# A change to a kernel

A Trainium2 kernel in raw Bass for eight cores. Each change is traced through the code before it is run; then its result is given, and at the end why.

## The inputs

From the reference program:

~~~python
kernel_name = 'mk_seq_preln_d1_jaxref_1024_773b11'
def setup_inputs(seed: int = 0):
    np.random.seed(seed)
    _w = jnp.asarray
    def _L0_attn_setup():
        import jax, jax.numpy as jnp
        import numpy as np
        key = jax.random.key(seed)
        ks = jax.random.split(key, 5)
        B, T, D = (4, 4096, 1024)
        x = jax.random.normal(ks[0], (B, T, D), dtype=jnp.float32)
        Wqkv = jax.random.normal(ks[1], (D, 3 * D), dtype=jnp.float32) * D ** (-0.5)
        bqkv = jax.random.normal(ks[2], (3 * D,), dtype=jnp.float32) * 0.02
        Wout = jax.random.normal(ks[3], (D, D), dtype=jnp.float32) * D ** (-0.5)
        bout = jax.random.normal(ks[4], (D,), dtype=jnp.float32) * 0.02
        return {'x': x, 'Wqkv': Wqkv, 'bqkv': bqkv, 'Wout': Wout, 'bout': bout}
    _L0_attn_in = _L0_attn_setup()
    def _L0_ffn_setup():
        import jax, jax.numpy as jnp
        import numpy as np
        LN_EPS = 1e-05
        def layer_norm(x, g, b):
            mu = jnp.mean(x, axis=-1, keepdims=True)
            var = jnp.mean(jnp.square(x - mu), axis=-1, keepdims=True)
            return (x - mu) * jax.lax.rsqrt(var + LN_EPS) * g + b
        def ternary_quant(w):
            scale = 1.0 / jnp.clip(jnp.mean(jnp.abs(w)), 1e-05)
            wq = jnp.clip(jnp.round(w * scale), -1.0, 1.0) / scale
            return w + jax.lax.stop_gradient(wq - w)
        key = jax.random.key(seed)
        ks = jax.random.split(key, 3)
        dim, hidden = (1024, 4096)
        B, S = (8, 1024)
        x = jax.random.normal(ks[0], (B, S, dim), dtype=jnp.float32)
        w1 = jax.random.normal(ks[1], (hidden, dim), dtype=jnp.float32) * 0.02
        w2 = jax.random.normal(ks[2], (dim, hidden), dtype=jnp.float32) * 0.02
        return {'x': x, 'ln1_g': jnp.ones((dim,), jnp.float32), 'ln1_b': jnp.zeros((dim,), jnp.float32), 'w1': w1, 'b1': jnp.zeros((hidden,), jnp.float32), 'ln2_g': jnp.ones((hidden,), jnp.float32), 'ln2_b': jnp.zeros((hidden,), jnp.float32), 'w2': w2, 'b2': jnp.zeros((dim,), jnp.float32)}
    _L0_ffn_in = _L0_ffn_setup()
    _d = {
        "L0_attn_x": _L0_attn_in["x"],
        "L0_attn_Wqkv": _L0_attn_in["Wqkv"],
        "L0_attn_bqkv": _L0_attn_in["bqkv"],
        "L0_attn_Wout": _L0_attn_in["Wout"],
        "L0_attn_bout": _L0_attn_in["bout"],
        "L0_ffn_ln1_g": _L0_ffn_in["ln1_g"],
        "L0_ffn_ln1_b": _L0_ffn_in["ln1_b"],
        "L0_ffn_w1": _L0_ffn_in["w1"],
        "L0_ffn_b1": _L0_ffn_in["b1"],
        "L0_ffn_ln2_g": _L0_ffn_in["ln2_g"],
        "L0_ffn_ln2_b": _L0_ffn_in["ln2_b"],
        "L0_ffn_w2": _L0_ffn_in["w2"],
        "L0_ffn_b2": _L0_ffn_in["b2"],
    }
    _x0 = _d["L0_attn_x"]
    _d["L0_attn_x"] = jax.random.normal(jax.random.fold_in(jax.random.key(seed), 1), (8, 4096, 1024), dtype=_x0.dtype)
    del _x0
    return _d
~~~

## The kernel

This version passes the check below. Parts that the changes do not touch are left out, as marked.

~~~python
import numpy as np
import ml_dtypes
from contextlib import ExitStack
from itertools import islice
import concourse.bass as bass
import concourse.mybir as mybir
from concourse.bass_utils import run_bass_kernel_spmd
F32 = mybir.dt.float32
BF16 = mybir.dt.bfloat16
FP8 = mybir.dt.float8e4
I8 = mybir.dt.int8
AF = mybir.ActivationFunctionType
ALU = mybir.AluOpType
AX = mybir.AxisListType
D = 1024
H = 4096
E3 = 3 * D
EPS = 1e-5
C_BQ = 0
C_G1 = 8
C_B1L = 16
# ... lines 22 to 24 left out
N_COLS = 120
# ... lines 26 to 33 left out
    def inc(self, inst, k=1):
        inst.then_inc(self.h, k)
        self.n += k
        return inst
def build_program(T):
    NT = T // 128
    NG = NT // 4
    nc = bass.Bass("TRN2", target_bir_lowering=False)
    x_d = nc.dram_tensor("x", [T, D], F32, kind="ExternalInput").ap()
    wqkv_d = nc.dram_tensor("wqkv", [D, E3], F32, kind="ExternalInput").ap()
    wout_d = nc.dram_tensor("wout", [D, D], F32, kind="ExternalInput").ap()
    w1t_d = nc.dram_tensor("w1t", [D, H], F32, kind="ExternalInput").ap()
    w2t_d = nc.dram_tensor("w2t", [H, D], F32, kind="ExternalInput").ap()
    cols_d = nc.dram_tensor("cols", [128, N_COLS], F32, kind="ExternalInput").ap()
    bkv_d = nc.dram_tensor("bkv", [1, 2 * D], F32, kind="ExternalInput").ap()
    bout_d = nc.dram_tensor("bout", [1, D], F32, kind="ExternalInput").ap()
# ... lines 50 to 56 stand in the diff
        sel_np[32 * j:32 * j + 2, 0:128] = 1.0
        sel_np[32 * j + 2:32 * j + 4, 128:256] = 1.0
# ... lines 59 to 62 left out
    with nc.sbuf_tensor("z1T", [128, 8 * T], BF16) as z1T:
        pass
    with nc.sbuf_tensor("hold_z", [128, 4 * T], F32) as hold_z:
# ... lines 66 to 73 left out
    identb = sb("identb", [128, 128], BF16)
    onesf = sb("onesf", [128, 128], F32)
    cols = sb("cols_sb", [128, N_COLS], F32)
    gb4 = sb("gb4", [128, 160], BF16)
    cst = sb("cst", [128, 4], F32)
    wpart = sb("wpart", [128, 64], F32)
    mc = sb("mc", [128, 12], F32)
    kvc = sb("kvc", [128, 16], F32)
    stA = sb("stA", [128, 64], F32)
    kst = sb("kst", [128, 12], F32)
    qst = sb("qst", [128, 16], F32)
    sB = sb("sB", [128, 64], F32)
# ... lines 86 to 92 left out
    with nc.sbuf_tensor("kb4", [128, 4 * D], F32) as kb4:
        pass
    wq = sbA("wq", [128, 8 * D], BF16)
    with nc.sbuf_tensor("hold_o", [128, 3 * D], F32) as hold_o:
# ... lines 97 to 99 left out
    xr = sbA("xr", [128, 4 * D], F32)
    with nc.sbuf_tensor("brow", [1, 2 * D], F32) as brow:
# ... lines 102 to 116 left out
    wst2 = sbB("wst2", [128, 3 * 512], F32)
# ... lines 118 to 122 left out
    z1 = sbB("z1", [128, 2 * D], BF16)
# ... lines 124 to 132 left out
    x2r = sbC("x2r", [128, 4 * D], F32)
# ... lines 134 to 136 left out
    h4r = sbC("h4r", [128, 4 * 512], BF16)
# ... lines 138 to 143 left out
    tps = p1.enter_context(nc.psum_tensor("tps", [128, D], BF16))
    mis = p1.enter_context(nc.psum_tensor("mis", [128, 512], F32))
    kvps = [p1.enter_context(nc.psum_tensor(f"kvps{i}", [128, D], F32)) for i in range(3)]
# ... lines 147 to 151 left out
    with nc.psum_tensor("zt2", [128, 1024], BF16) as zt2:
# ... lines 153 to 158 left out
    with nc.psum_tensor("zt3", [128, 1024], BF16) as zt3:
# ... lines 160 to 163 left out
    y2x = p3.enter_context(nc.psum_tensor("y2x", [128, 512], F32))
    y2p = [p3.enter_context(nc.psum_tensor(f"y2p{i}", [128, D], F32)) for i in range(2)]
    p3.close()
    y1p = [y1p0, y1p1]
    def S(name):
# ... lines 169 to 175 stand in the diff
    kwl = [S(f"kwl{i}") for i in range(8)]
    vwl = [S(f"vwl{i}") for i in range(8)]
    wql = S("wql"); wol = [S(f"wol{i}") for i in range(2)]
    idl = S("idl"); coll = S("coll"); bkl = S("bkl"); bkm = S("bkm"); bkd = S("bkd"); boutl = S("boutl")
    b2l = S("b2l"); sell = S("sell")
    cini = S("cini"); gbd = S("gbd")
    bnd = S("bnd"); lsd = S("lsd"); h1d = S("h1d"); tpd = S("tpd"); hev = S("hev")
    kvm = S("kvm"); kve = S("kve"); knd = S("knd"); pd = S("pd"); acd = S("acd")
# ... lines 184 to 195 stand in the diff
             + [hold_o[:, q * D:(q + 1) * D] for q in range(3)]
             + [hold_z[:, (12 + q) * D:(13 + q) * D] for q in range(4)])
# ... lines 198 to 231 left out
    NH = N1H + 2 * 32
    halves = [list(range(3 * t, min(3 * t + 3, NH))) for t in range(NT)]
    assert 3 * (NT - 2) >= NH
# ... lines 235 to 240 left out
        c, qd = i // 4, i % 4
        return w1q[:, c * H + qd * 1024:c * H + (qd + 1) * 1024]
# ... lines 243 to 249 stand in the diff
            return w1_src(i)[:, hh * 512:(hh + 1) * 512]
        r, hh = (h - N1H) // 2, h % 2
        return w2_src(r)[:, hh * 512:(hh + 1) * 512]
# ... lines 253 to 258 left out
    def xslot(n):
        return xr[:, (n % 4) * D:(n % 4 + 1) * D]
    def x2slot(t):
        return x2r[:, (t % 4) * D:(t % 4 + 1) * D]
    def rows(dram, t):
        return dram[t * 128:(t + 1) * 128, :]
# ... lines 265 to 268 left out
    def qchunk(s, e):
        q4 = qT[:, :].rearrange("p (r k) -> p r k", r=4)
        if s % 2 == 0:
            return q4[:, e // 2, (e % 2) * 512:(e % 2 + 1) * 512]
        o = (e % 2) * 512 + (e // 2) * 128
        return q4[:, :, o:o + 128]
# ... lines 275 to 285 left out
    ZT, ZIN = 2, 3
    def zgroup(slot):
        return z1T[:, slot * 4096:(slot + 1) * 4096]
    def ztile(n):
        zg = zgroup(n // 4).rearrange("p (c t) -> p c t", c=8)
        return zg[:, :, (n % 4) * 128:(n % 4 + 1) * 128]
# ... lines 292 to 299 stand in the diff
    def w2blk(r, hh):
        o = hh * 16384 + r * 512
# ... lines 302 to 305 left out
    def s3d(st):
        return st[:, :].rearrange("p (r t) -> p r t", r=16)
    def left(p, r, u):
# ... lines 309 to 315 left out
        st = {3: s4t, 5: s1t, 6: s2t}[p]
# ... lines 317 to 339 left out
    def rd_of(g, p, u):
        return 14 * (g - 1) + pseq.index((p, u)) + 1
    def out_order(g):
        return [4 * g + i for i in ((0, 1, 2, 3) if g == 0 else (2, 3, 0, 1))]
    stores = [t for g in range(NG) for t in out_order(g)]
    with es, nc.Block() as block:
        @block.sync
# ... lines 347 to 366 stand in the diff
            sy.wait_ge(kwl[6].h, 16)
            load_x(3)
            for j in range(NT):
                sy.wait_ge(h1d.h, j + 1)
                if j < 4:
                    sy.wait_ge((vwl[1], vwl[3], vwl[5], vwl[7])[j].h, 16)
                load_x(j + 4)
                if j == 2:
                    sy.wait_ge(bkm.h, 2)
# ... lines 376 to 406 stand in the diff
        def _(gp):
            for c in range(8):
                kwl[c].inc(gp.dma_start(out=wkv[:, c * 2 * D:c * 2 * D + D],
                                        in_=wqkv_d[c * 128:(c + 1) * 128, D:2 * D]), 16)
            for c in range(8):
                vwl[c].inc(gp.dma_start(out=wkv[:, c * 2 * D + D:(c + 1) * 2 * D],
                                        in_=wqkv_d[c * 128:(c + 1) * 128, 2 * D:3 * D]), 16)
            acd.inc(gp.memset(acc[:, :], 0.0))
            def accumulate(u):
                gp.wait_ge(pd.h, u + 1)
                gp.wait_ge(acd.h, u + 1)
                acd.inc(gp.tensor_tensor(out=acc[:, :], in0=acc[:, :], in1=vbuf(u),
                                         op=ALU.add))
            for j in range(NT):
                if j >= 1:
                    accumulate(j - 1)
                if 22 <= j < 26:
                    gp.wait_ge(wca.h, held_done(j - 22))
# ... lines 425 to 427 left out
                if j == 29:
                    gp.wait_ge(wca.h, held_done(4, 5, 6))
# ... lines 430 to 433 left out
            gp.wait_ge(acd.h, NT + 1)
# ... lines 435 to 437 left out
            def xb(t):
                n = NT + t
                if t == 0:
                    gp.wait_ge(boutl.h, 16)
                gp.wait_ge(xl[n % 4].h, 16 * (n // 4 + 1))
                xbd.inc(gp.tensor_tensor(out=xslot(n), in0=xslot(n), in1=boutb[:, :],
                                         op=ALU.add))
            def norm_add(s, e):
                gp.wait_ge(qrd.h, 8 * s + e + 1)
                b = sq[:, (e % 2) * 512:(e % 2 + 1) * 512]
                if e == 0:
                    if s >= 1:
                        gp.wait_ge(qnm.h, s)
                    nad.inc(gp.tensor_copy(out=nacc[:, :], in_=b))
                else:
                    gp.wait_ge(nad.h, 8 * s + e)
# ... lines 454 to 460 left out
            for t in range(NT):
                s, i = t // 4, t % 4
                if t + 1 < NT:
                    xb(t + 1)
# ... lines 465 to 470 stand in the diff
                    gp.wait_ge(sqd.h, k + 1)
                    a = accq[:, (g % 2) * 512:(g % 2 + 1) * 512]
                    b = sqb[:, (m % 2) * 512:(m % 2 + 1) * 512]
                    if m == 0:
                        if g >= 2:
                            gp.wait_ge(smm.h, g - 1)
                        aqd.inc(gp.tensor_copy(out=a, in_=b))
                    else:
                        gp.wait_ge(aqd.h, k)
                        aqd.inc(gp.tensor_tensor(out=a, in0=a, in1=b, op=ALU.add))
                if g == 0:
                    gp.wait_ge(cbd.h, 2)
                for t in range(4) if g == 0 else ():
                    gp.wait_ge(x2l[t % 4].h, 16 * (t // 4 + 1))
# ... lines 485 to 487 left out
        def _(sc):
# ... lines 489 to 491 left out
            def ln_std(n, tile_scale, tile_bias):
                st = stA[:, (n % 4) * 16:(n % 4 + 1) * 16]
                sc.wait_ge(bnd.h, n + 1)
                lsd.inc(sc.activation(out=st[:, 14:15], in_=st[:, 13:14], func=AF.Sqrt,
                                      scale=tile_scale, bias=tile_bias))
            def wplace(i):
                return wslot(ring_of[i]) if i in ring_of else held_at[wseq[i][1]]
            def load_w(n):
                i = wload[n]
                kind, ch = wseq[i]
                src = w2_src(ch) if kind == "m2" else w1_src(ch)
# ... lines 503 to 506 left out
            def consume(i):
                kind, ch = wseq[i]
# ... lines 509 to 511 left out
                if kind in ("q1", "h1"):
                    r = round_no[i]
                    if r == 0:
                        sc.wait_ge(msc.h, 1)
# ... lines 516 to 521 left out
                else:
                    col = ch if kind == "m1" else 32 + ch
                    junk = wplace(i)
                    if i not in ring_of:
                        junk = jk[:, :]
                        sc.drain()
                    wca.inc(sc.activation(out=junk, in_=wplace(i), func=AF.Abs,
                                          accum_out=wpart[:, col:col + 1]))
                    if i not in ring_of:
                        sc.drain()
# ... lines 532 to 534 left out
            def h1_norm(n):
                st = stA[:, (n % 4) * 16:(n % 4 + 1) * 16]
                sc.wait_ge(rsd.h, n + 1)
                if n >= 2:
                    sc.wait_ge(tpd.h, n - 1)
                h1d.inc(sc.activation(out=h1[:, (n % 2) * D:(n % 2 + 1) * D], in_=xslot(n),
                                      func=AF.Identity, scale=st[:, 15:16],
                                      bias=st[:, 13:14]))
            def k_norm(j):
# ... lines 544 to 547 left out
                sc.drain()
# ... lines 549 to 570 left out
            for j in range(NK, NT):
                if NK < j < NT - 3:
                    ln_std(j + 3, 1.0, cst[:, 0:1])
                k_norm(j)
                if NK < j < NT - 3:
                    h1_norm(j + 3)
# ... lines 577 to 585 stand in the diff
                    sc.wait_ge(q2d.h, h - 1)
                k = 1 if h < N1H else 3
# ... lines 588 to 596 stand in the diff
                src = ps
                if s % 2 == 1:
# ... lines 599 to 606 stand in the diff
                    sc.wait_ge(nad.h, 8 * s + e - 1)
# ... lines 608 to 633 stand in the diff
            for h in range(3):
                load_w2(h)
            for e in range(7):
                q_chunk(0, e)
            for t in range(NT):
                s, i = t // 4, t % 4
                if t == 0:
# ... lines 641 to 667 stand in the diff
                if k >= 2:
                    sc.wait_ge(aqd.h, k - 1)
                sqd.inc(sc.activation(out=sqb[:, (m % 2) * 512:(m % 2 + 1) * 512],
                                      in_=h4r[:, (m % 4) * 512:(m % 4 + 1) * 512],
                                      func=AF.Square))
            def gelu(k):
                m = k % 32
                sc.wait_ge(y1d.h, k + 1)
                if k >= 4:
                    sc.wait_ge(asd.h, k - 3)
                gld.inc(sc.activation(out=h4r[:, (m % 4) * 512:(m % 4 + 1) * 512],
                                      in_=y1p[m % 2][:, :], func=AF.Gelu,
                                      scale=mc[:, 0:1],
                                      bias=cols[:, C_B1F + m:C_B1F + m + 1]))
            sc.wait_ge(atm.h, NT)
# ... lines 683 to 689 stand in the diff
                    if k >= 2:
                        gelu(k)
# ... lines 692 to 705 stand in the diff
        @block.tensor
        def _(te):
            def transposes(j):
# ... lines 709 to 712 left out
                for c in range(8):
                    mm = te.transpose(out=tps[:, c * 128:(c + 1) * 128],
                                      in_=hs[:, c * 128:(c + 1) * 128],
                                      identity=identb[:, :])
                tpd.inc(mm)
            def kv_part(j, v, c):
                ps = kvps[kv_pos[j, v] % 3]
                for hh in range(2):
                    w0 = c * 2 * D + v * D + hh * 512
                    mm = te.matmul(out=ps[:, hh * 512:(hh + 1) * 512],
# ... lines 723 to 726 left out
            def kv_mm(j, v):
# ... lines 728 to 730 left out
                for c in range(8):
                    mm = kv_part(j, v, c)
# ... lines 733 to 739 left out
            def bias_rows(v):
                for k in range(2):
                    o = v * D + k * 512
                    mm = te.matmul(out=kvps[1 + v][:, k * 512:(k + 1) * 512],
# ... lines 744 to 764 left out
            for c in range(8):
                te.wait_ge(vwl[c].h, 16)
                for u in range(NK):
                    if c == 0:
                        te.wait_ge(kve.h, u + 1)
                    mm = kv_part(u, 1, c)
# ... lines 771 to 783 left out
            def q_mm(s, e):
# ... lines 785 to 789 left out
                if k in (8, 9):
                    te.wait_ge(qrd.h, k - 1)
                elif k >= 11:
                    te.wait_ge(qrd.h, k - 2)
                elif k in (6, 7):
                    te.wait_ge(qrd.h, k - 5)
                for c in range(8):
                    mm = te.matmul(out=qpsum(s, e),
# ... lines 798 to 801 left out
            def column_sums(r0, r1):
                if r0 == 0:
                    te.wait_ge(gbd.h, 1)
                    te.wait_ge(qrd.h, 8 * NG)
                for r in range(r0, r1, 4):
                    te.wait_ge(q2d.h, N1H + 2 * r + 8)
                    for hh in range(2):
                        for j in range(4):
                            mm = te.matmul(out=qps[hh][32 * j:32 * j + 32, :],
                                           lhsT=gb4[:, (r + j) * 4:(r + j) * 4 + 32],
                                           rhs=w2blk(r + j, hh),
                                           start=(r == 0), stop=(r == 28),
# ... lines 814 to 833 stand in the diff
                for k in range(4):
                    mm = te.matmul(out=mis[:, 16 + k:17 + k],
                                   lhsT=nacc[:, k * 128:(k + 1) * 128],
                                   rhs=onesf[:, 0:1], start=True, stop=True)
                qnm.inc(mm)
            def attn(s, i):
                t = 4 * s + i
                if t >= 2:
                    te.wait_ge(x2d.h, t - 1)
                if t == 0:
                    te.wait_ge(qrd.h, 6)
                for c in range(8):
                    if t == 0:
# ... lines 847 to 853 stand in the diff
                                       rhs=wout[:, c * D + hh * 512:c * D + (hh + 1) * 512],
                                       start=(c == 0), stop=(c == 7))
                atm.inc(mm)
# ... lines 857 to 859 left out
            te.wait_ge(msc.h, 2)
            for e in range(8):
                mm = te.matmul(out=mis[:, 8 + e:9 + e], lhsT=acc[:, e * 128:(e + 1) * 128],
                               rhs=onesf[:, 0:1], start=True, stop=True)
            kvf.inc(mm)
            q_mm(0, 6)
            q_mm(0, 7)
# ... lines 867 to 873 stand in the diff
                    if i == 0:
                        query_norms(s)
                    q_mm(s + 1, 2 * i + 1)
                elif i == 0:
                    column_sums(0, 4)
# ... lines 879 to 891 stand in the diff
                    te.wait_ge(rwd.h, 2)
                if k >= 2:
                    te.wait_ge(gld.h, k - 1)
                for c in range(8):
                    mm = te.matmul(out=y1p[m % 2][:, :],
                                   lhsT=w1q[:, c * H + m * 128:c * H + (m + 1) * 128],
                                   rhs=zmoving(ZT, c),
                                   start=(c == 0), stop=(c == 7))
                y1d.inc(mm)
            def product(g, p, u):
                if p == 1:
# ... lines 903 to 906 left out
                    te.wait_ge(h4d.h, 32 * g + 16)
                elif p == 2:
                    if g >= 2:
                        te.wait_ge(y2r.h, rd_of(g - 1, 3, u))
                    te.wait_ge(h4d.h, 32 * g + 32)
                elif p == 4 and u == 0:
                    te.wait_ge(asd.h, 32 * g + 32)
# ... lines 914 to 919 left out
                for r in range(16):
                    mm = te.matmul(out=pbank(p, u), lhsT=left(p, r, u), rhs=right(p, r),
# ... lines 922 to 924 left out
            def statistics(g):
                te.wait_ge(aqd.h, 32 * g + 32)
                te.wait_ge(asd.h, 32 * g + 32)
                for i in range(4):
# ... lines 929 to 931 left out
                    mm = te.matmul(out=mis[:, 28 + i:29 + i],
                                   lhsT=accq[:, (g % 2) * 512 + i * 128:(g % 2) * 512 + (i + 1) * 128],
                                   rhs=onesf[:, 0:1], start=True, stop=True)
                smm.inc(mm)
            def y2_mm(g, i):
# ... lines 937 to 941 left out
                for m in range(32):
# ... lines 943 to 949 stand in the diff
                                       rhs=w2blk(m, hh),
                                       start=(m == 0), stop=(m == 31))
                y2d.inc(mm)
            zround = [(1, 1), (2, 1), (4, 1), (6, 1)]
            for g in range(NG):
                for m in range(32):
                    y1_mm(g, m)
                    if g == 0 and m == 8:
                        te.wait_ge(x2d.h, NT)
                        te.wait_ge(sell.h, 16)
                        for part in range(2):
                            for hh in range(2):
                                mm = te.matmul(out=y2p[1 - part][:, hh * 512:(hh + 1) * 512],
# ... lines 963 to 965 left out
                            bcm.inc(mm)
# ... lines 967 to 972 left out
                for p, u in pseq:
                    product(g, p, u)
# ... lines 975 to 981 stand in the diff
            dv.memset(cst[:, 0:1], EPS)
            dv.memset(cst[:, 1:2], EPS * EPS)
            dv.memset(cst[:, 2:3], 0.0)
            cini.inc(dv.drain())
            def stats(n):
                st = stA[:, (n % 4) * 16:(n % 4 + 1) * 16]
                xs = xslot(n)
                dv.bn_stats(out=st[:, 0:6], in_=xs[:, 0:512])
                dv.bn_stats(out=st[:, 6:12], in_=xs[:, 512:1024])
                dv.drain()
                bnd.inc(dv.bn_aggr(out=st[:, 12:14], in_=st[:, 0:12]))
            def rstd(n):
                st = stA[:, (n % 4) * 16:(n % 4 + 1) * 16]
                dv.wait_ge(lsd.h, n + 1)
                dv.reciprocal(out=st[:, 15:16], in_=st[:, 14:15])
                dv.drain()
                rsd.inc(dv.tensor_scalar(out=st[:, 13:14], in0=st[:, 12:13],
                                         scalar1=st[:, 15:16], scalar2=-1.0,
                                         op0=ALU.mult, op1=ALU.mult))
# ... lines 1001 to 1038 left out
            def product(j):
# ... lines 1040 to 1042 left out
                dv.drain()
# ... lines 1044 to 1046 left out
            def means(j):
                for w, at, last in ((0, STEP_M1, m1_last), (1, STEP_M2, m2_last)):
                    if j == at:
                        dv.wait_ge(wca.h, last + 1)
                        mrd.inc(dv.reduce_sum(out=mc[:, 8 + w:9 + w],
                                              in_=wpart[:, 32 * w:32 * w + 32], axis=AX.X))
                    if j == at + 2 or (j == NT and at + 2 == NT):
# ... lines 1054 to 1057 left out
                        dv.drain()
                        msc.inc(dv.reciprocal(out=mc[:, 2 * w + 1:2 * w + 2],
                                              in_=mc[:, 2 * w:2 * w + 1]))
                        dv.drain()
# ... lines 1062 to 1083 left out
            for j in range(NK, NT):
# ... lines 1085 to 1098 left out
                if j == 4:
# ... lines 1100 to 1102 left out
                    for k0, c0 in ((0, C_G2), (2, C_B2L)):
                        src = cols[:, c0:c0 + 32]
                        dv.tensor_copy(out=g3[:, :, k0], in_=src)
                        dv.drain()
                        last = dv.tensor_tensor(out=g3[:, :, k0 + 1], in0=src,
                                                in1=g3[:, :, k0], op=ALU.subtract)
                    gbd.inc(last)
            evac_v(NT - 1)
            product(NT - 1)
            for i in of_step[NT - 1]:
# ... lines 1113 to 1118 stand in the diff
                    dv.wait_ge(kvm.h, 2 * NT)
                q2d.inc(dv.tensor_scalar(out=half_dst(h),
# ... lines 1121 to 1123 left out
            def residual(s, i):
                t = 4 * s + i
                dv.wait_ge(atm.h, t + 1)
                dv.wait_ge(xbd.h, t + 1)
# ... lines 1128 to 1131 left out
                dv.drain()
            def weight_sum(p, q):
# ... lines 1134 to 1137 left out
                last = dv.tensor_tensor(out=out[:, f], in0=in0[:, f], in1=in1[:, f],
                                        saturate=False, op=ALU.subtract)
                if q == 3:
                    td.inc(last)
                    dv.drain()
# ... lines 1143 to 1155 left out
            dv.drain()
# ... lines 1157 to 1162 left out
            dv.drain()
# ... lines 1164 to 1169 left out
            for t in range(NT):
                s, i = t // 4, t % 4
                if i == 0:
# ... lines 1173 to 1177 left out
                    dv.drain()
# ... lines 1179 to 1182 left out
                                               in_=qps[hh][:, :]))
                residual(s, i)
# ... lines 1185 to 1194 stand in the diff
                    weight_sum(5, 1)
            def h4_chunk(g, m):
                k = 32 * g + m
                a = accs[:, (g % 2) * 512:(g % 2 + 1) * 512]
                hr = h4r[:, (m % 4) * 512:(m % 4 + 1) * 512]
                dv.wait_ge(gld.h, k + 1)
                if m == 0 and g >= 1:
                    dv.wait_ge(y2d.h, y2_done(g - 1))
                h4d.inc(dv.tensor_scalar(out=h4T[:, m * 512:(m + 1) * 512], in0=hr,
                                         scalar1=cols[:, C_G2 + m:C_G2 + m + 1],
                                         scalar2=None, op0=ALU.mult))
                first = 3 if g == 0 else 0
                src = a if m <= first else y2x[:, :]
                dst = a if m < first or m == 31 else y2x[:, :]
# ... lines 1209 to 1215 stand in the diff
                    asd.inc(dv.tensor_copy(out=dst, in_=hr))
                else:
                    asd.inc(dv.tensor_tensor(out=dst, in0=src, in1=hr, op=ALU.add))
            def tail(g, i):
                t = 4 * g + i
                sv = sB[:, (g % 2) * 32:(g % 2 + 1) * 32]
                xs = x2slot(t)
# ... lines 1223 to 1226 left out
                dv.drain()
# ... lines 1228 to 1230 left out
            def moments(g):
# ... lines 1232 to 1237 left out
                dv.drain()
                dv.tensor_tensor(out=sv[:, 8:12], in0=sv[:, 0:4], in1=sv[:, 0:4],
                                 op=ALU.mult)
                dv.drain()
                vr2.inc(dv.tensor_tensor(out=sv[:, 12:16], in0=sv[:, 4:8], in1=sv[:, 8:12],
                                         op=ALU.subtract))
            def factors(g):
# ... lines 1245 to 1247 left out
                dv.drain()
# ... lines 1249 to 1252 left out
                dv.drain()
            def constants(g, i):
                t = 4 * g + i
                xs = x2slot(t)
# ... lines 1257 to 1259 left out
                dv.drain()
                dv.tensor_tensor(out=xs, in0=xs, in1=beta2b[:, :], op=ALU.add)
                dv.drain()
            def add_product(g, p, u):
                dv.wait_ge(y2d.h, y2_done(g - 1) + pseq.index((p, u)) + 1)
                for i, hh in reads[p, u]:
# ... lines 1266 to 1268 left out
                    xs = x2slot(i)[:, hh * 512:(hh + 1) * 512]
                    last = dv.scalar_tensor_tensor(
# ... lines 1271 to 1274 left out
                if p in (7, 3):
                    od.inc(dv.drain())
                else:
                    dv.drain()
            for g in range(NG):
                for m in range(32):
# ... lines 1281 to 1283 left out
                    if g == 0 and m == 9:
# ... lines 1285 to 1290 left out
                        cbd.inc(dv.scalar_tensor_tensor(out=beta2b[:, :], in0=y2p[0][:, :],
                                                        scalar=mc[:, 2:3], in1=beta2b[:, :],
                                                        op0=ALU.mult, op1=ALU.add))
                if g == 0:
                    dv.drain()
                    for q in range(3):
                        weight_sum(7, q)
# ... lines 1298 to 1303 stand in the diff
                    tail(0, 1)
                    weight_sum(6, 3)
# ... lines 1306 to 1311 left out
                dv.drain()
                ssd.inc(dv.tensor_tensor(out=s3d(s1t), in0=hq(0, 1), in1=hq(1, 1), op=ALU.add))
                dv.drain()
# ... lines 1315 to 1335 left out
def _shard_inputs(inputs):
# ... lines 1337 to 1342 left out
    cols = np.concatenate(
# ... lines 1344 to 1363 left out
    T = per_core[0]["x"].shape[0]
# ... lines 1365 to 1367 left out
~~~

## The check

Each version is built for the chip and then run in the instruction-level simulator with its race detector on. The run must end, and the outputs must be finite and agree with the reference within bounds. A version can fail by a data race, a semaphore race, a deadlock, NaN or inf, wrong values, a read of memory that it has not written, or a refusal by the build. The simulator fills memory that was never written with NaN and refuses most reads of bytes that still belong to an earlier tile. The race detector takes semaphore waits and drains, with what follows from them, as order. Queue order serves between TensorE's matmuls and transposes, except in the row-tile case below; on another engine it does not order a compute instruction's write after an earlier compute instruction's read, whatever the distance. It also counts as data races, when nothing orders them, two engines on one PSUM bank and 32-partition quadrant, reads included; two matmuls from different row tiles of one tiling mode into one bank and quadrant; and two Pool instructions in which different Q7 cores both read or both write the same 16 partitions, the cores being counted from each operand's start partition. A wait on an engine's compute instruction covers its earlier compute instructions. Most reads of SBUF or PSUM bytes last written under another tensor's name are refused, padding included.

## Change 1, to the kernel above

~~~diff
--- before.py
+++ after.py
@@ -50,7 +50,6 @@
     b2_d = nc.dram_tensor("b2", [1, D], F32, kind="ExternalInput").ap()
     out_d = nc.dram_tensor("out", [T, D], F32, kind="ExternalOutput").ap()
     x2_d = nc.dram_tensor("x2scr", [T, D], F32, kind="Internal").ap()
-    zs_d = nc.dram_tensor("zscr", [T, D], BF16, kind="Internal").ap()
     ident_d = nc.inline_tensor(np.eye(128, dtype=np.float32).astype(ml_dtypes.bfloat16))
     sel_np = np.zeros((128, 256), np.float32)
     for j in range(4):
@@ -169,7 +168,7 @@
         return Sem(nc, es, name)
     xl = [S(f"xl{i}") for i in range(4)]
     wl = [S(f"wl{i}") for i in range(4)]
-    w2l = [S(f"w2l{i}") for i in range(3)]
+    w2l = [S(f"w2l{i}") for i in range(7)]
     x2s = [S(f"x2s{i}") for i in range(4)]
     x2l = [S(f"x2l{i}") for i in range(4)]
     ost = [S(f"ost{i}") for i in range(4)]
@@ -184,12 +183,12 @@
     wca = S("wca"); mrd = S("mrd"); mmm = S("mmm"); msc = S("msc"); q1d = S("q1d")
     kvf = S("kvf"); q0e = S("q0e"); wsd = S("wsd")
     qmm = S("qmm"); qrd = S("qrd"); nad = S("nad"); qnm = S("qnm"); qns = S("qns")
-    atm = S("atm"); xbd = S("xbd"); x2d = S("x2d"); rsd = S("rsd"); r2d = S("r2d"); z1d = S("z1d")
+    atm = S("atm"); xbd = S("xbd"); x2d = S("x2d"); rsd = S("rsd"); r2d = S("r2d"); qev = S("qev")
     q2d = S("q2d")
     y1d = S("y1d"); gld = S("gld"); sqd = S("sqd"); aqd = S("aqd"); h4d = S("h4d"); asd = S("asd")
     smm = S("smm"); vr2 = S("vr2"); sd2 = S("sd2"); y2d = S("y2d"); od = S("od")
-    zst = [S(f"zst{i}") for i in range(2)]
-    zld = S("zld"); ztd = S("ztd"); zad = S("zad")
+    xnl = [S(f"xnl{i}") for i in range(2)]
+    gsd = S("gsd"); grd = S("grd"); znd = S("znd"); ztd = S("ztd"); zad = S("zad")
     td = S("td"); ssd = S("ssd"); y2r = S("y2r")
     xb2 = S("xb2"); csm = S("csm"); rwd = S("rwd"); bcm = S("bcm"); cbd = S("cbd")
     holds = ([kb4[:, q * D:(q + 1) * D] for q in range(4)]
@@ -243,7 +242,10 @@
     def wslot(s):
         return wst[:, s * 1024:(s + 1) * 1024]
     def w2slot(h):
-        return wst2[:, (h % 3) * 512:(h % 3 + 1) * 512]
+        r = h % 7
+        if r < 3:
+            return wst2[:, r * 512:(r + 1) * 512]
+        return hold_z[:, (r - 3) * 512:(r - 2) * 512]
     def half_src(h):
         if h < N1H:
             i, hh = NQ1 + h // 2, h % 2
@@ -292,8 +294,16 @@
     def zblock(n, c):
         o = (n // 4) * 4096 + c * 512 + (n % 4) * 128
         return z1T[:, o:o + 128]
-    def ztok(i, c):
-        o = ZIN * 4096 + i * D + c * 128
+    def xnslot(n):
+        o = ZIN * 2048 + (n % 2) * D
+        return hold_z[:, o:o + D]
+    def zrow(n):
+        src = z1 if n < 4 else h4r
+        return src[:, (n % 2) * D:(n % 2 + 1) * D]
+    def zbank(n):
+        return zt2 if n < 4 else zt3
+    def zcol(n, c):
+        o = ZT * 4096 + c * 512 + (n % 4) * 128
         return z1T[:, o:o + 128]
     def zmoving(slot, c):
         return z1T[:, slot * 4096 + c * 512:slot * 4096 + (c + 1) * 512]
@@ -347,20 +357,15 @@
         def _(sy):
             def load_x(n):
                 xl[n % 4].inc(sy.dma_start(out=xslot(n), in_=rows(x_d, n % NT)), 16)
-            def store_z(t):
-                sy.wait_ge(z1d.h, t + 1)
-                zst[t % 2].inc(sy.dma_start(out=rows(zs_d, t),
-                                            in_=z1[:, (t % 2) * D:(t % 2 + 1) * D]), 16)
-            def load_z(g):
-                for k in range(2):
-                    sy.wait_ge(zst[k].h, 16 * (2 * g + 2))
-                if g == 0:
+            def store_x2(t):
+                sy.wait_ge(x2d.h, t + 1)
+                x2s[t % 4].inc(sy.dma_start(out=rows(x2_d, t), in_=xslot(NT + t)), 16)
+            def load_xn(n):
+                if n < 2:
                     sy.wait_ge(qmm.h, 8 * (ZIN + 1))
                 else:
-                    sy.wait_ge(ztd.h, 4 * g)
-                zld.inc(sy.dma_start(
-                    out=zgroup(ZIN).rearrange("p (i d) -> p i d", i=4),
-                    in_=zs_d[g * 512:(g + 1) * 512, :].rearrange("(i p) d -> p i d", p=128)), 16)
+                    sy.wait_ge(znd.h, n - 1)
+                xnl[n % 2].inc(sy.dma_start(out=xnslot(n), in_=rows(x2_d, n)), 16)
             load_x(0)
             load_x(1)
             load_x(2)
@@ -376,31 +381,41 @@
                     sy.wait_ge(vwl[6].h, 16)
                     for n in range(4):
                         wl[n].inc(sy.dma_start(out=wslot(n), in_=w1_src(wseq[n][1])), 16)
-            for t in range(NT - 4):
-                store_z(t)
-                sy.wait_ge(x2s[t % 4].h, 16 * (t // 4 + 1))
-                load_x(NT + t + 4)
-                if t == 16:
-                    load_z(0)
-            for t in range(NT - 4, NT):
-                store_z(t)
+            for t in range(NT):
+                store_x2(t)
+                if t + 4 < NT:
+                    sy.wait_ge(x2s[t % 4].h, 16 * (t // 4 + 1))
+                    sy.wait_ge(bnd.h, NT + t + 1)
+                    load_x(NT + t + 4)
+                if t == 20:
+                    load_xn(0)
+                    load_xn(1)
+                if t in (28, 29):
+                    load_xn(t - 26)
             for k in range(4):
                 sy.wait_ge(x2s[k].h, 16 * (NT // 4))
+            load_xn(4)
+            load_xn(5)
             for t in range(4):
                 x2l[t].inc(sy.dma_start(out=x2slot(t), in_=rows(x2_d, t)), 16)
-            for k in range(2):
-                sy.wait_ge(zst[k].h, 16 * (NT // 2))
+            sy.wait_ge(ztd.h, 4)
             sell.inc(sy.dma_start(out=selb[:, :], in_=sel_d.ap()), 16)
             b2l.inc(sy.dma_start(out=beta2b[:, :], in_=b2_d.broadcast_to([128, D])), 16)
-            load_z(1)
             for k, t in enumerate(stores):
+                g = k // 4
+                if g >= 1 and k % 4 == 0 and g + 1 < NG:
+                    load_xn(4 * g + 6)
+                    load_xn(4 * g + 7)
                 sy.wait_ge(od.h, k + 1)
                 ost[t % 4].inc(sy.dma_start(out=rows(out_d, t), in_=x2slot(t)), 16)
                 if t + 4 < NT:
                     sy.wait_ge(ost[t % 4].h, 16 * (t // 4 + 1))
                     x2l[t % 4].inc(sy.dma_start(out=x2slot(t), in_=rows(x2_d, t + 4)), 16)
-                if k % 4 == 3 and k // 4 + 2 < NG:
-                    load_z(k // 4 + 2)
+                if g == 0:
+                    load_xn(6 + k)
+                elif k % 4 == 3 and g + 2 < NG:
+                    load_xn(4 * g + 8)
+                    load_xn(4 * g + 9)
             for k in range(4):
                 sy.wait_ge(ost[k].h, 16 * (NT // 4))
         @block.gpsimd
@@ -465,6 +480,7 @@
                 if s + 1 < NG:
                     norm_add(s + 1, 2 * i)
                     norm_add(s + 1, 2 * i + 1)
+            gp.wait_ge(xbd.h, NT)
             for g in range(NG):
                 for m in range(32):
                     k = 32 * g + m
@@ -577,9 +593,9 @@
                 for i in of_step[j]:
                     consume(i)
             def load_w2(h):
-                w2l[h % 3].inc(sc.dma_start(out=w2slot(h), in_=half_src(h)), 16)
+                w2l[h % 7].inc(sc.dma_start(out=w2slot(h), in_=half_src(h)), 16)
             def round2(h):
-                sc.wait_ge(w2l[h % 3].h, 16 * (h // 3 + 1))
+                sc.wait_ge(w2l[h % 7].h, 16 * (h // 7 + 1))
                 if h == N1H:
                     sc.wait_ge(msc.h, 2)
                 if h >= 2:
@@ -588,9 +604,9 @@
                 r2d.inc(sc.activation(out=r82[:, (h % 2) * 512:(h % 2 + 1) * 512],
                                       in_=w2slot(h), func=AF.Identity,
                                       scale=mc[:, k:k + 1], bias=cst[:, 2:3]))
-                if h >= 1 and h + 2 < NH:
+                if h >= 1 and h + 6 < NH:
                     sc.wait_ge(r2d.h, h)
-                    load_w2(h + 2)
+                    load_w2(h + 6)
             def q_chunk(s, e):
                 sc.wait_ge(qmm.h, 8 * s + e + 1)
                 ps = qpsum(s, e)
@@ -599,8 +615,8 @@
                     src = ps.rearrange("p (r k) -> p r k", r=4)
                 if s >= 1:
                     sc.wait_ge(atm.h, 4 * (s - 1) + e // 2 + 1)
-                    sc.activation(out=qchunk(s, e), in_=src, func=AF.Identity,
-                                  bias=cols[:, C_BQ + e:C_BQ + e + 1])
+                    qev.inc(sc.activation(out=qchunk(s, e), in_=src, func=AF.Identity,
+                                          bias=cols[:, C_BQ + e:C_BQ + e + 1]))
                 else:
                     sc.wait_ge(q0e.h, e + 1)
                 if s >= 1 or e >= 2:
@@ -608,26 +624,36 @@
                 qrd.inc(sc.activation(out=sq[:, (e % 2) * 512:(e % 2 + 1) * 512],
                                       in_=ps, func=AF.Square,
                                       bias=cols[:, C_BQ + e:C_BQ + e + 1]))
-            def z1_norm(t):
-                st = stA[:, (t % 4) * 16:(t % 4 + 1) * 16]
-                sc.wait_ge(rsd.h, NT + t + 1)
-                if t == 0:
+            def z_std(s):
+                if s == 0:
+                    sc.wait_ge(msc.h, 2)
+                sc.wait_ge(bnd.h, NT + 4 * s + 4)
+                var = sB[:, 8 * s:8 * s + 8].rearrange("p (t k) -> p t k", k=2)[:, :, 1]
+                gsd.inc(sc.activation(out=wpart[:, 4 * s:4 * s + 4], in_=var, func=AF.Sqrt,
+                                      scale=1.0 + EPS, bias=cst[:, 1:2]))
+            def z_norm(n):
+                g = n // 4
+                sc.wait_ge(xnl[n % 2].h, 16 * (n // 2 + 1))
+                sc.wait_ge(grd.h, g + 1)
+                if n == 0:
                     sc.wait_ge(knd.h, NT)
-                if t >= 2:
-                    sc.wait_ge(zst[t % 2].h, 16 * (t // 2))
-                z1d.inc(sc.activation(out=z1[:, (t % 2) * D:(t % 2 + 1) * D],
-                                      in_=xslot(NT + t), func=AF.Identity,
-                                      scale=st[:, 15:16], bias=st[:, 13:14]))
-            def z_evac(g, n, src):
-                sc.wait_ge(ztd.h, 4 * g + n + 1)
-                for c in (2 * n, 2 * n + 1):
-                    zad.inc(sc.activation(out=zmoving(ZT, c),
-                                          in_=src[:, (c % 2) * 512:(c % 2 + 1) * 512],
-                                          func=AF.Identity,
-                                          scale=cols[:, C_G1 + c:C_G1 + c + 1],
-                                          bias=cols[:, C_B1L + c:C_B1L + c + 1]))
-            def store_x2(t):
-                x2s[t % 4].inc(sc.dma_start(out=rows(x2_d, t), in_=xslot(NT + t)), 16)
+                if n % 4 >= 2:
+                    sc.wait_ge(ztd.h, n - 1)
+                elif g >= 1:
+                    sc.wait_ge(asd.h, 32 * g)
+                    sc.wait_ge(h4d.h, 32 * g)
+                znd.inc(sc.activation(out=zrow(n), in_=xnslot(n), func=AF.Identity,
+                                      scale=wpart[:, n:n + 1],
+                                      bias=wpart[:, 32 + n:33 + n]))
+            def z_evac(n):
+                sc.wait_ge(ztd.h, n + 1)
+                src = zbank(n)
+                for c in range(8):
+                    last = sc.activation(out=zcol(n, c), in_=src[:, c * 128:(c + 1) * 128],
+                                         func=AF.Identity,
+                                         scale=cols[:, C_G1 + c:C_G1 + c + 1],
+                                         bias=cols[:, C_B1L + c:C_B1L + c + 1])
+                zad.inc(last)
             sc.wait_ge(wca.h, NW)
             sc.wait_ge(q1d.h, NQ1)
             boutl.inc(sc.dma_start(out=boutb[:, :], in_=bout_d.broadcast_to([128, D])), 16)
@@ -641,27 +667,30 @@
                     q_chunk(0, 7)
                 elif (t - 1) // 4 + 1 < NG:
                     q_chunk((t - 1) // 4 + 1, 2 * ((t - 1) % 4) + 1)
-                if t >= 1:
-                    ln_std(NT + t - 1, 1.0 + EPS, cst[:, 1:2])
-                    store_x2(t - 1)
+                if t == 0:
+                    for h in range(3, 7):
+                        load_w2(h)
                 for h in halves[t][:1]:
-                    round2(h)
-                if t >= 1:
-                    z1_norm(t - 1)
-                for h in halves[t][1:2]:
                     round2(h)
                 if i == 0:
                     sc.wait_ge(qnm.h, s + 1)
                     qns.inc(sc.activation(out=qst[:, (s % 2) * 8:(s % 2) * 8 + 4],
                                           in_=mis[:, 16:20], func=AF.Sqrt))
+                    if s >= 1:
+                        z_std(s - 1)
                 if s + 1 < NG:
                     q_chunk(s + 1, 2 * i)
-                for h in halves[t][2:]:
+                elif i == 0:
+                    z_norm(0)
+                    z_norm(1)
+                elif i < 3:
+                    z_evac(i - 1)
+                    z_norm(i + 1)
+                else:
+                    z_evac(2)
+                    z_evac(3)
+                for h in halves[t][1:]:
                     round2(h)
-                if s + 1 == NG:
-                    z_evac(0, i, zt2)
-            ln_std(2 * NT - 1, 1.0 + EPS, cst[:, 1:2])
-            store_x2(NT - 1)
             def square(k):
                 m = k % 32
                 sc.wait_ge(gld.h, k + 1)
@@ -683,7 +712,6 @@
             sc.wait_ge(msc.h, 1)
             for k in range(2):
                 gelu(k)
-            z1_norm(NT - 1)
             for g in range(NG):
                 for m in range(32):
                     k = 32 * g + m
@@ -692,14 +720,22 @@
                     if m >= 1:
                         square(k - 1)
                 square(32 * g + 31)
+                n = 4 * g + 4
                 if g + 1 < NG:
-                    z_evac(g + 1, 0, zt3)
+                    z_norm(n)
+                    z_norm(n + 1)
+                    z_evac(n)
+                    z_norm(n + 2)
                 sv = sB[:, (g % 2) * 32:(g % 2 + 1) * 32]
                 sc.wait_ge(vr2.h, g + 1)
                 sd2.inc(sc.activation(out=sv[:, 16:20], in_=sv[:, 12:16], func=AF.Sqrt))
                 if g + 1 < NG:
-                    for n in range(1, 4):
-                        z_evac(g + 1, n, zt3)
+                    if g == 0:
+                        z_std(NG - 1)
+                    z_evac(n + 1)
+                    z_norm(n + 3)
+                    z_evac(n + 2)
+                    z_evac(n + 3)
                     sc.drain()
                     sc.activation(out=kst[:, 0:1], in_=cst[:, 2:3], func=AF.Gelu,
                                   bias=cst[:, 2:3])
@@ -814,20 +850,19 @@
                                            tile_position=(0, 32 * j), skip_group_check=True)
                 if r1 == 32:
                     csm.inc(mm)
-            def z_transposes(g, n, dst):
+            def z_transposes(n):
+                te.wait_ge(znd.h, n + 1)
                 if n == 0:
-                    te.wait_ge(zld.h, 16 * (g + 1))
-                if g == 0 and n == 0:
                     te.wait_ge(qrd.h, 8 * NG)
-                if n >= 1:
-                    te.wait_ge(zad.h, 8 * g + 2 * n)
-                elif g >= 1:
-                    te.wait_ge(gld.h, 32 * g)
-                for c in (2 * n, 2 * n + 1):
-                    for i in range(4):
-                        o = (c % 2) * 512 + i * 128
-                        mm = te.transpose(out=dst[:, o:o + 128], in_=ztok(i, c),
-                                          identity=identb[:, :])
+                else:
+                    te.wait_ge(zad.h, n)
+                if n >= 4 and n % 4 == 0:
+                    te.wait_ge(gld.h, 8 * n)
+                zs, dst = zrow(n), zbank(n)
+                for c in range(8):
+                    mm = te.transpose(out=dst[:, c * 128:(c + 1) * 128],
+                                      in_=zs[:, c * 128:(c + 1) * 128],
+                                      identity=identb[:, :])
                 ztd.inc(mm)
             def query_norms(s):
                 te.wait_ge(nad.h, 8 * s + 8)
@@ -847,7 +882,7 @@
                         te.wait_ge(wsd.h, c + 1)
                         te.wait_ge(q0e.h, c + 1)
                     elif i == 0:
-                        te.wait_ge(qrd.h, 8 * s + c + 1)
+                        te.wait_ge(qev.h, 8 * (s - 1) + c + 1)
                     for hh in range(2):
                         mm = te.matmul(out=patt[t % 2][:, hh * 512:(hh + 1) * 512],
                                        lhsT=qblock(s, c, i),
@@ -867,7 +902,9 @@
             for t in range(NT):
                 s, i = t // 4, t % 4
                 if t == NT - 1:
+                    z_transposes(2)
                     column_sums(24, 32)
+                    z_transposes(3)
                 attn(s, i)
                 if s + 1 < NG:
                     q_mm(s + 1, 2 * i)
@@ -879,13 +916,12 @@
                     query_norms(s)
                     column_sums(4, 8)
                 elif t < NT - 1:
+                    z_transposes(i - 1)
                     column_sums(8 * i, 8 * i + 8)
-                if s + 1 == NG:
-                    z_transposes(0, i, zt2)
             def y1_mm(g, m):
                 k = 32 * g + m
                 if m == 0:
-                    te.wait_ge(zad.h, 8 * g + 8)
+                    te.wait_ge(zad.h, 4 * g + 4)
                 if k == 0:
                     te.wait_ge(q1d.h, NQ1)
                     te.wait_ge(q2d.h, N1H)
@@ -943,7 +979,7 @@
                     if i == 0:
                         te.wait_ge(h4d.h, 32 * g + m + 1)
                     if m == 16:
-                        z_transposes(1, i, zt3)
+                        z_transposes(4 + i)
                     for hh in range(2):
                         mm = te.matmul(out=y2p[t % 2][:, hh * 512:(hh + 1) * 512],
                                        lhsT=h4T[:, m * 512 + i * 128:m * 512 + (i + 1) * 128],
@@ -975,7 +1011,7 @@
                     if (p, u) == (2, 0):
                         statistics(g)
                     if (p, u) in zround and g + 1 < NG:
-                        z_transposes(g + 1, zround.index((p, u)), zt3)
+                        z_transposes(4 * g + 4 + zround.index((p, u)))
         @block.vector
         def _(dv):
             dv.memset(onesf[:, :], 1.0)
@@ -1113,6 +1149,22 @@
                 if i in round_no:
                     clip1(wseq[i][1])
             means(NT)
+            def stats_x2(t):
+                st = stA[:, (t % 4) * 16:(t % 4 + 1) * 16]
+                xs = xslot(NT + t)
+                dv.bn_stats(out=st[:, 0:6], in_=xs[:, 0:512])
+                dv.bn_stats(out=st[:, 6:12], in_=xs[:, 512:1024])
+                dv.drain()
+                bnd.inc(dv.bn_aggr(out=sB[:, 2 * t:2 * t + 2], in_=st[:, 0:12]))
+            def z_factors(s):
+                dv.wait_ge(gsd.h, s + 1)
+                r = wpart[:, 4 * s:4 * s + 4]
+                mean = sB[:, 8 * s:8 * s + 8].rearrange("p (t k) -> p t k", k=2)[:, :, 0]
+                dv.reciprocal(out=r, in_=r)
+                dv.drain()
+                grd.inc(dv.scalar_tensor_tensor(out=wpart[:, 32 + 4 * s:36 + 4 * s], in0=mean,
+                                                scalar=-1.0, in1=r, op0=ALU.mult,
+                                                op1=ALU.mult))
             def clip2(h):
                 dv.wait_ge(r2d.h, h + 1)
                 if h == N1H:
@@ -1185,10 +1237,11 @@
                 if i > 0:
                     for h in halves[t][:2]:
                         clip2(h)
-                stats(NT + t)
+                stats_x2(t)
                 for h in halves[t][2:]:
                     clip2(h)
-                rstd(NT + t)
+                if i == 1 and s >= 1:
+                    z_factors(s - 1)
                 if t == NT - 2:
                     weight_sum(5, 0)
                 if t == NT - 1:
@@ -1209,7 +1262,7 @@
                 if m >= 1:
                     dv.wait_ge(asd.h, k)
                 if g == 0 and m == first:
-                    dv.wait_ge(zad.h, 8)
+                    dv.wait_ge(zad.h, 4)
                 if m == 31 and g >= 2:
                     dv.wait_ge(smm.h, g - 1)
                 if m == 0:
@@ -1298,6 +1351,7 @@
                     moments(0)
                     weight_sum(7, 3)
                     factors(0)
+                    z_factors(NG - 1)
                     tail(0, 0)
                     for q in range(3):
                         weight_sum(6, q)
~~~

### Trace

1. The hunks, in order (T = 4096, NT = 32, NG = 8, from the input x of (8, 4096, 1024), one batch per core).
 - `zs_d` is removed.
 - `w2l` goes from 3 to 7 semaphores.
 - `z1d`, `zst`, `zld` go; `qev`, `xnl`, `gsd`, `grd`, `znd` come.
 - `w2slot` gets 7 slots: three in `wst2`, four in `hold_z[:, 0:2048]`.
 - `ztok` is replaced by `xnslot`, `zrow` (`z1` or `h4r`), `zbank` (`zt2` or `zt3`), `zcol`.
 - Sync: `store_x2` moves there; `load_xn` reads `x2_d` into `hold_z`.
 - Pool: one `xbd` wait.
 - Scalar: prefetch distance 6; `qev` on the q evacuation; `z_std`, `z_norm`, new `z_evac`; new order in the query loop and after each group.
 - Tensor: `z_transposes(n)` per token tile; `zad` counts per tile; attention waits on `qev`.
 - Vector: `stats_x2` into `sB`, `z_factors` into `wpart`; `zad` 8 becomes 4.

2. `w2slot`. Slots 3 to 6 occupy `hold_z[:, 0:2048]` F32, 8192 bytes, which is z1T group 0 (4096 BF16). Is group 0 still being read? `load_w2(3..6)` follows `q_chunk(0, 7)`, whose wait is `qmm >= 8`, the eighth product of s = 0. The q_mm operand line is left out; by the same count `load_xn` waits `qmm >= 8 * (ZIN + 1)` for group 3. Reuse: `load_w2(h + 6)` follows `r2d >= h`, so round2(h-1), the reader of slot (h+6)%7, is complete. Reads and DMA writes share the name `hold_z`. Closed.

3. `xnslot` covers `hold_z[:, 6144:8192]`, group 3, two slots of 1024. `load_xn(0)` waits `qmm >= 32`. `load_xn(n)` waits `znd >= n - 1`, so z_norm(n-2) has finished with the slot. Does x2_d already hold the rows? At t = 20 the x2s waits for tiles 0 and 1 have passed, and at t = 28, 29 those for tiles 2 and 3 have. Tiles from 4 on come after all four `x2s[k] >= 128` waits. Written before read.

4. `store_x2` and `load_x(NT + t + 4)`. The slot's last readers are the store (waited by x2s) and `stats_x2(t)` (waited by `bnd >= NT + t + 1`). The former z1_norm read of xslot is gone, so its wait goes with it. Closed.

5. `wpart` and `sB`. z_std(0) waits `msc >= 2`, which follows the reductions of wpart. z_std(s) waits `bnd >= NT + 4*s + 4`, z_factors waits `gsd >= s + 1`, z_norm waits `grd >= g + 1`. stats_x2 writes columns 2t and 2t+1, up to 63. Does group 0's `sv`, columns 0 to 31, hit a live mean? z_factors(0..3) are done in the query loop. Columns 56 to 63 serve s = 7, are read by z_std(7) and z_factors(7) at the end of group 0, and belong to `sv` only from group 1. Closed on the printed lines.

6. Last query trips, for a cycle.
 - t = 28: scalar runs z_norm(0), z_norm(1).
 - Tensor at t = 29, 30: z_transposes(0), z_transposes(1).
 - Scalar at t = 29: z_evac(0) waits `ztd >= 1`; z_norm(2) waits `ztd >= 1` and `xnl[0] >= 32`, fed by load_xn(2) at sync t = 28 after `znd >= 1`.
 - t = 30: z_evac(1) and z_norm(3).
 - Tensor at t = 31: z_transposes(2) needs `znd >= 3`, z_transposes(3) needs `zad >= 3`, given by z_evac(2).
 Each wait has a producer not behind it. y1_mm(0, 0) waits `zad >= 4`. No cycle is found.

7. Group end, g = 0. Scalar's order is printed: `square(32 * g + 31)`, then z_norm(4), z_norm(5), z_evac(4), z_norm(6), then `vr2 >= 1`. `zrow(4)` is `h4r[:, 0:1024]`, `zrow(5)` is `h4r[:, 1024:2048]`. The last contents of h4r are chunks 28, 29, 30, 31 in columns 0, 512, 1024, 1536. Their readers are Vector's h4_chunk and Scalar's own `square`, `in_=h4r[:, (m % 4) * 512:...]`.
 For Vector, `asd >= 32` and `h4d >= 32` cover all chunks. The question is Scalar's own reads: the check states that queue order on Scalar does not order a write after an earlier read.

8. How the gelu stream is covered: before gelu(k), the last square is k-2, which waited `aqd >= k - 3`. Pool's aqd k-3 follows `sqd >= k - 3`, so squares up to k-4 are complete, exactly the earlier reader of gelu(k)'s slot. That reuse is ordered through Pool.

9. z_norm(4): square(31) waited `aqd >= 30`, which implies `sqd >= 30`, squares 0 to 29. z_norm(4) overwrites chunks 28 and 29. Ordered, with nothing to spare.

10. z_norm(5) overwrites chunks 30 and 31. That needs `sqd >= 32`, by Scalar's own wait, by a drain or through Pool. Its waits are `xnl[1] >= 48` (loaded after the x2 stores and `znd >= 4`, before group 0's squares matter), `grd >= 2` (query phase), `asd >= 32`, `h4d >= 32`. Do the last two carry square(31)? h4_chunk waits `gld`, `y2d` (g >= 1), `asd >= k`, `zad` at m = first, and `smm` only for g >= 2; none descends from squares 30 and 31. gld 32 precedes square(31). Between the two sits only z_norm(4), whose waits are alike. No drain stands there.
 So square(31) reads `h4r[:, 1536:2048]` and z_norm(5) writes the same bytes with no semaphore path between them; square(30) likewise at 1024:1536.

11. Does the old order explain why this was safe? Before, after square(31) came z_evac, which does not write h4r, then `vr2`, which moments(g) increments. Only after that does a gelu write h4r again, with statistics' `aqd >= 32 * g + 32` ahead of it through smm as far as the printed waits go. The new z_norm(5) stands ahead of the vr2 wait. The Trainium skill's page on PSUM calls the ScalarE queue strict FIFO, which speaks of issue; its ScalarE page says back-to-back ACTIVATEs overlap by about 93 ns, so it gives no completion fence.

12. Later groups: g = 6, n = 28, 29. z_norm(29) waits `asd >= 224`; Vector's path holds `smm >= 6`, group 5's statistics at most. Squares 222 and 223 remain unordered. The fault repeats for every g from 0 to 6.

13. Remaining places, briefly. z_norm(6), (7) write h4r after `ztd >= 5`, `ztd >= 6`, so the transposes have read. zt3: z_transposes(4) waits `gld >= 32`, and y1_mm(1, 0) waits `zad >= 8`. z_evac(4..7) writes zcol group ZT after transposes issued behind the y1 matmuls. `qev` counts 8(s-1)+c+1 match eight increments per s >= 1. Closed.

14. Weighing. Build, space, deadlock and stale-name checks show no printed fault. The one fault is the missing order between Scalar's read in square(32g+30), square(32g+31) and its write in z_norm(4g+5) of `h4r[:, 1024:2048]`. It does not depend on the schedule, since no wait or drain links the pair. The forecast is a data race in SBUF, first met at the end of group 0.

Verdict before the run: it fails with a data race (chance of passing: 8 in 100).

### Result

The version failed with a data race.

~~~text
RaceCondition: Single-core race (core 0)
WRITE(x2r) without proper synchronization with prior op READ(xr) which is DVE instruction #611, but this WRITE is only synchronized with DVE instructions through #610. The current op is SDMA packets on HWDGE queue of SP (qSPDynamicHW) engines 0,1,2,3,4,5,6,7,8,9,10,11,12,13,14,15 (#109 on engine 0).
Prior Instruction I-13877 : DVE BNStats out=[dt.float32@stA_set+48:[[64, 128], [1, 6]]] in=[dt.float32@xr_set+3072:[[4096, 128], [1, 512]]] 
Current Instruction I-294 :  SP DMACopy out=[dt.float32@x2r_set+3072:[[4096, 128], [1, 1024]]] in=[dt.float32@x2scr_set+393216:[[1024, 128], [1, 1024]]] queue=qSPDynamicHW mode=Copy oob_is_err=True cce_op=AluOpType.bypass single_packet=False ant_dge_precooked=True  update:S[x2l3]+=16
~~~

## Trying a fix

DVE instruction #611 is the first `bn_stats` of `stats_x2(31)`, reading slot 3 of `xr`; SP's tile-3 load (`x2l3`) writes those bytes as `x2r`. The change lets DVE read `xslot` with only `x2s` on SP's tail path: `bnd` waits exist for `t + 4 < NT`, and `zst`, which followed the statistics, is gone. `bnd >= 2 * NT` before the x2 loads supplies it. The same slip: `z_norm(5)` overwrites `h4r` while `square(30)` and `square(31)` may read; a Scalar drain orders them. A recount also finds a likely cycle: `z_norm(6)` wants `xnl[0] >= 64`, but `load_xn(6)` stands behind `od >= 1`, `tail(0, 0)`, `factors(0)` and the later `sd2`. Group 0's `load_xn(6 + k)` must precede the `od` wait.

~~~diff
--- before.py
+++ after.py
@@ -397,4 +397,5 @@
             load_xn(4)
             load_xn(5)
+            sy.wait_ge(bnd.h, 2 * NT)
             for t in range(4):
                 x2l[t].inc(sy.dma_start(out=x2slot(t), in_=rows(x2_d, t)), 16)
@@ -407,4 +408,6 @@
                     load_xn(4 * g + 6)
                     load_xn(4 * g + 7)
+                if g == 0:
+                    load_xn(6 + k)
                 sy.wait_ge(od.h, k + 1)
                 ost[t % 4].inc(sy.dma_start(out=rows(out_d, t), in_=x2slot(t)), 16)
@@ -412,7 +415,5 @@
                     sy.wait_ge(ost[t % 4].h, 16 * (t // 4 + 1))
                     x2l[t % 4].inc(sy.dma_start(out=x2slot(t), in_=rows(x2_d, t + 4)), 16)
-                if g == 0:
-                    load_xn(6 + k)
-                elif k % 4 == 3 and g + 2 < NG:
+                if g >= 1 and k % 4 == 3 and g + 2 < NG:
                     load_xn(4 * g + 8)
                     load_xn(4 * g + 9)
@@ -723,4 +724,5 @@
                 n = 4 * g + 4
                 if g + 1 < NG:
+                    sc.drain()
                     z_norm(n)
                     z_norm(n + 1)
~~~

`bnd` gains NT counts from `stats` and NT from `stats_x2`, so 64 is reached and covers both halves of slot 3. The drain finishes squares 30 and 31 before `h4r` is rewritten. `load_xn(6)` to `load_xn(9)` then wait only on `znd` 5 to 8, which need no later `od`. The remaining risk is an alias or order in left-out lines, hidden so far by the first race; it weighs noticeably. Chance of passing: 68 in 100.

The patched version passed the check.

The run confirms the patch as a whole; it was not run on a chip, and no hunk was tested alone. "with only `x2s` on SP's tail path" is false: `store_x2` also waits `x2d`. The `od` cycle does not need the left-out lines of `factors(0)`: the printed `z_factors(NG - 1)` stands before `tail(0, 0)` and waits `gsd >= 8`, which `z_std(NG - 1)` gives only after `z_norm(6)` in Scalar's order. Left out is only the line that gives the first `od`, which is taken to be in `tail(0, 0)` or later. The patch cures the reported race. Given up: tile 0 to 2 reloads wait for tile 31's statistics, `z_norm(4)` for squares 30 and 31, and group 0's stores for `znd`.

## Why change 1 failed

The rule, from the check: outside TensorE's queue order, a write must be ordered after an earlier compute instruction's read by semaphore waits or drains, with what follows from them, and a wait on an engine's compute instruction covers that instruction and its engine's earlier compute instructions, but not that engine's later ones. `x2d >= 32` covers tile 31's residual and so the statistics of tiles 28 to 30, but not those of tile 31, which come after it.

Before the change, Sync's `store_z(31)` waited `z1d`, which follows the statistics through `rsd`. The old `zst` wait for the last tiles stood after the `x2r` loads, so it was not what ordered them. On a chip the store and reload delay makes damage improbable, yet nothing orders them, so harm is unclear.

The trace in hindsight. The outcome was reached by a wrong cause: steps 7 to 12 blame `z_norm(5)` against `square(31)`. That race is likely real, but no run reported it; the patched version orders the pair by a drain.

Step 4 holds for `load_x(NT + t + 4)`, but its "Closed" is premature: for t = 28 to 31 Sync has no such `bnd` wait, and the step omits the `x2r` loads into the same bytes, the reported fault.

Step 14, "The one fault": false; the `x2r` race is another. Its "deadlock ... show no printed fault" is also false if the first `od` comes from `tail(0, 0)` or later (left out): `load_xn(6)` follows `od >= 1`, `tail(0, 0)` follows `z_factors(NG - 1)` and its `gsd >= 8`, and Scalar reaches `z_std(NG - 1)` only after `z_norm(6)`, which waits for `load_xn(6)`. The patched version issues `load_xn(6)` before that `od` wait; no run showed the deadlock.

To carry over. When a change drops a wait, check each later write, loads included, into the same bytes, under any tensor name, for the last tiles, which a guard like `if t + 4 < NT` leaves without a wait.
